# A change to a kernel

A Trainium2 kernel in raw Bass. Each change is traced through the code before it is run; then its result is given, and at the end why.

## The inputs

The reference program's inputs, by name, type and shape:

~~~text
x: float32 [4, 512, 256]
ctx_1024: float32 [4, 1601, 256]
L0_attn_Wq: float32 [256, 1024]
L0_attn_Wk: float32 [256, 1024]
L0_attn_Wv: float32 [256, 1024]
L0_attn_Wo: float32 [1024, 256]
L0_attn_bo: float32 [256]
L0_attn_rel_pos_bias: float32 [16, 256]
L0_xattn_Wq: float32 [256, 256]
L0_xattn_bq: float32 [256]
L0_xattn_Wkv: float32 [512, 256]
L0_xattn_bkv: float32 [512]
L0_xattn_q_gamma: float32 [16]
L0_xattn_k_gamma: float32 [16]
L0_ffn_classifier_weight: float32 [40, 256]
L0_ffn_e_score_correction_bias: float32 [40]
L0_ffn_gate_up_proj: float32 [40, 256, 256]
L0_ffn_down_proj: float32 [32, 256, 128]
~~~

## The kernel

This version passes the check below. Parts that the changes do not touch are left out, as marked.

~~~python
import math
from collections import namedtuple
from contextlib import ExitStack
import concourse.bass as bass
from concourse import mybir
F32 = mybir.dt.float32
F32R = mybir.dt.float32r
I32 = mybir.dt.int32
ALU = mybir.AluOpType
ACT = mybir.ActivationFunctionType
AX = mybir.AxisListType
P = 128
B, T, D = 4, 512, 256
KD = D // P
TT = T // P
H = 16
DH = 64
# ... lines 18 to 23 left out
E_ROUTED, E_ALL, TOP_K, INTER = 32, 40, 6, 128
ROUTE_SCALE = 2.5
TILES = B * TT
LN_EPS = 1e-5
RMS_EPS = 1.1920928955078125e-07
RSQRT_MAGIC = 0x5F3759DF
REGION = B * T
# ... lines 31 to 40 stand in the diff
class Chain:
    def __init__(self, eng, sem):
        self.eng, self.sem, self.n = eng, sem, 0
    def then_wait(self, ins):
        self.n += 1
        ins.then_inc(self.sem, 1)
        self.eng.wait_ge(self.sem, self.n)
def rsqrt(dve, chain, out, x, tmp, done=None):
# ... lines 49 to 51 left out
        chain.then_wait(dve.scalar_tensor_tensor(out=tmp, in0=out, scalar=-0.5, in1=out,
                                                 op0=ALU.mult, op1=ALU.mult))
        chain.then_wait(dve.tensor_tensor(tmp, tmp, x, ALU.mult))
        last = dve.scalar_tensor_tensor(out=out, in0=tmp, scalar=1.5, in1=out,
                                        op0=ALU.add, op1=ALU.mult)
# ... lines 57 to 60 left out
def layernorm(dve, chain, out, x, tiles, stats, mean_var, var, rstd, tmp, done=None):
    for t in range(tiles):
        last = dve.bn_stats(stats[:, t, :], x[:, t, :])
    chain.then_wait(last)
    for t in range(tiles):
        last = dve.bn_aggr(mean_var[:, t, :], stats[:, t, :])
# ... lines 67 to 69 left out
    for t in range(tiles):
        last = dve.tensor_scalar(out[:, t, :], x[:, t, :], mean_var[:, t, 0:1], rstd[:, t:t + 1],
                                 ALU.subtract, ALU.mult)
# ... lines 73 to 79 stand in the diff
    SLOTS = 6
    SCORES = 3
    OUTS = PAIRS + 2
    BIAS_W = T + P
    NORM_X_AT = 12
    LOAD_X_AT = 15
    ADD_BO_AT = 20
    LOAD_XN_AT = 27
    LOADS_AT = STEPS * B - 5
    HALVES_AT = STEPS * B + 3
    NORM_AT = STEPS * B + 5
    FIRST = 26 - STEPS
    LAST = STEPS * B + LOAD_X_AT + 1
    CLEARED = E_ROUTED * B * T // P // (STEPS * B)
# ... lines 94 to 113 left out
    with ExitStack() as ctx:
        def sb(name, shape, dt=F32):
            return ctx.enter_context(nc.sbuf_tensor("sa_" + name, shape, dt))
        def bank(name):
            return ctx.enter_context(nc.psum_tensor("sa_" + name, [P, 512], F32))
        def sem(name):
            return held.enter_context(nc.semaphore("sa_" + name))
# ... lines 121 to 123 left out
        wo_sb = sb("wo", [P, PAIRS, D])
        bo_row = sb("bo", [P, D])
# ... lines 126 to 144 left out
        sums = sb("sums", [P, 2 * STEPS])
        recip = sb("recip", [P, 2 * STEPS])
        blank = sb("blank", [P, ROW])
# ... lines 148 to 183 left out
        filled = sem("filled")
# ... lines 185 to 187 left out
        def wait_out(eng, f):
            if act_out[f]:
                eng.wait_ge(fill_out_act, act_out[f])
            if dve_out[f]:
                eng.wait_ge(fill_out, dve_out[f])
# ... lines 193 to 198 left out
        def pt_blocks(h, r):
            at = pt_at(h, 0, r)
# ... lines 201 to 204 left out
        def value_step(s):
            pair, at = divmod(s - LAG_PV - (TT - 1), TT)
            return (pair, at) if 0 <= pair < PAIRS * B and at in (0, 2) else None
        def run_sync(sp, first_loads):
            sp.dma_start(xn[:], x[0].rearrange("(t p) d -> p t d", p=P)).then_inc(xn_in, 16)
            sp.dma_start(ext[:, P:P + BIAS_LEN], bias_rev).then_inc(bias_in, 16)
            for n, (r, w) in enumerate(zip(raw, (wq, wk, wv))):
                sp.dma_start(r.rearrange("p (c n) -> p c n", c=KD),
                             w.rearrange("(c p) n -> p c n", p=P)).then_inc(w_in[n], 16)
                if n == 0:
                    sp.wait_ge(ext_done, 2)
                    sp.dma_start(ext_scratch, ext).then_inc(ext_out, 16)
            sp.wait_ge(ext_out, 16)
            def load_toeplitz(p):
                sp.dma_start(toeplitz[:, 2 * p:2 * p + 2, :],
                             bass.AP(ext_scratch.tensor, 2 * p * BIAS_W + 1,
                                     [[1, P], [BIAS_W, 2], [1, T]])).then_inc(toep_in[p], 16)
            load_toeplitz(0)
            sp.dma_start(x_sb[:], x[0].rearrange("(t p) d -> p t d", p=P)).then_inc(x_in, 16)
            sp.dma_start(bo_row[:], bo.partition_broadcast(P)).then_inc(bo_in, 16)
            def clear_rows(first, blocks):
                sp.dma_start(rows[1 + first * P:1 + (first + blocks) * P, :]
                             .rearrange("(n p) w -> p n w", p=P),
                             blank[:].unsqueeze(1).to_broadcast([P, blocks, ROW])).then_inc(filled, 16)
            for s in range(FIRST, LAST):
                b, i = divmod(s, STEPS)
                if 0 <= s < STEPS * B:
                    if s == 0:
# ... lines 233 to 243 stand in the diff
                    clear_rows(CLEARED * STEPS * B, 1)
                    for p in range(1, PAIRS):
                        load_toeplitz(p)
                    sp.dma_start(wo_sb[:], wo.rearrange("(c p) n -> p c n", p=P)).then_inc(wo_in, 16)
# ... lines 248 to 253 left out
                if i == LOAD_X_AT and b >= 1:
                    sp.wait_ge(fill_out, dve_out[fill_at["y", b - 1, TT - 1]])
                    sp.dma_start(x1[b - 1].rearrange("(t p) d -> p t d", p=P), x_sb[:]
                                 ).then_inc(x1_out, 16)
                    if b < B:
# ... lines 259 to 265 stand in the diff
            pool.affine_select(out=ident[:], in_=ident[:], compare_op=ALU.not_equal, fill=1.0,
                               base=0, pattern=[[-1, P]], channel_multiplier=1
                               ).then_inc(ident_ready, 1)
            pool.memset(blank[:], 0.0).then_inc(blank_ready, 1)
            pool.wait_ge(bo_in, 16)
            for s in range(STEPS * B):
                b, i = divmod(s, STEPS)
                for t in (2 * s, 2 * s + 1):
                    h, r, w = tile_of(t)
                    col = t % (2 * STEPS)
# ... lines 276 to 278 left out
                if i == ADD_BO_AT:
                    pool.wait_ge(x_in, 16 * (b + 1))
                    pool.tensor_tensor(x_sb[:], x_sb[:], bo_row[:].unsqueeze(1)
                                       .to_broadcast([P, TT, D]), ALU.add).then_inc(x_bo_ready, 1)
        def run_tensor(pe):
            def product(out, parts, chunks):
# ... lines 285 to 291 left out
            def fill(this):
# ... lines 293 to 309 left out
                elif kind == "v":
                    half, t = divmod(i, TT)
# ... lines 312 to 324 left out
            def scores(s):
# ... lines 326 to 332 left out
                for n, (u, v) in enumerate(((q_hi, k_hi), (q_hi, k_lo), (q_lo, k_hi))):
                    for a in range(2):
                        rows = slice(a * DH, (a + 1) * DH)
# ... lines 336 to 376 left out
        def run_scalar(act):
            def high(this):
# ... lines 379 to 386 left out
                elif kind == "v":
                    half, t = divmod(i, TT)
# ... lines 389 to 395 left out
            def exps(t):
# ... lines 397 to 399 left out
                act.activation(probs[:, t % SLOTS, 0:w], probs[:, t % SLOTS, 0:w], ACT.Exp,
                               bias=neg_max[:, i:i + 1], scale=-1.0,
                               accum_out=sums[:, i:i + 1]).then_inc(exp_ready, 1)
# ... lines 403 to 422 left out
        def run_vector(dve, first_halves, first_norm):
            chain = Chain(dve, dve_chain)
            def low(this):
# ... lines 426 to 437 left out
                if kind == "xt":
                    dve.tensor_tensor(xt_lo[:, i, :], pf[f % 2][:], xt_hi[:, i, :].bitcast(F32),
                                      ALU.subtract).then_inc(fill_out, 1)
                    return
                hi, lo = ((q_hi, q_lo), (k_hi, k_lo))[kind == "k"]
                dve.tensor_tensor(lo[pair % 2][:], pf[f % 2][:], hi[pair % 2][:].bitcast(F32),
                                  ALU.subtract).then_inc(fill_out, 1)
# ... lines 445 to 490 left out
            for n, (r, hi, lo) in enumerate(zip(raw, w_hi, w_lo)):
# ... lines 492 to 495 left out
                dve.tensor_tensor(lo[:].rearrange("p c n -> p (c n)"), r,
                                  hi[:].rearrange("p c n -> p (c n)").bitcast(F32),
                                  ALU.subtract).then_inc(w_ready, 1)
            for s in range(FIRST + 1, LAST):
# ... lines 500 to 510 left out
                if 0 <= s < STEPS * B:
                    dve.wait_ge(exp_ready, 2 * s + 2)
                    dve.reciprocal(recip[:, 2 * i:2 * i + 2], sums[:, 2 * i:2 * i + 2]
# ... lines 514 to 528 left out
        def weights_used(eng):
            eng.wait_ge(fill_psum, fill_at["k", B - 1, PAIRS - 1] + 1)
        def finished(eng):
# ... lines 532 to 538 stand in the diff
def cross_attention(nc, held, finished, psum_left, x1, ctx_t, wq_t, bq, wkv_t, bkv, q_gamma, k_gamma, x2, cls_t, score_bias, rows,
                    picked, sent):
    SAFE = 40.0
    ROWS = 2 * XD
# ... lines 543 to 547 left out
    LAG_PV = 2
    RING = 6
    TURNED = 3
    Q_RING = 6
# ... lines 552 to 562 stand in the diff
    CUTS = -(-KT // 2)
    CUT_AT = {4: 2, 6: 3, 12: 4, 17: 5, 21: 6}
# ... lines 565 to 569 left out
    CUT_Q_AT = [16, 29]
    LOAD_AT = {5: 4, 7: 5, 13: 6}
    LOAD_NEXT_AT = {18: 0, 22: 1, 32: 2, 34: 3}
    LOAD_X_AT = 15
    STORE_AT = 6
    NORM_X_AT = 44
# ... lines 576 to 582 stand in the diff
    ROUTE_CONSTS_AT = (B - 2, 36)
# ... lines 584 to 590 stand in the diff
    SENDS_IN_16 = 24
    WEIGHTS_AT = (B - 1, 21)
# ... lines 593 to 597 left out
    def quad(j):
        b, r = divmod(j, SLOTS)
# ... lines 600 to 602 left out
    def step_of(b, s):
        if (b, s) in ROUTE:
            return ROUTE[b, s]
# ... lines 606 to 612 left out
    act_out, dve_out, prepared, before = {}, {}, {}, {}
# ... lines 614 to 635 left out
    with ExitStack() as ctx:
        def sb(name, shape, dt=F32):
            return ctx.enter_context(nc.sbuf_tensor("xa_" + name, shape, dt))
        def sem(name):
            return held.enter_context(nc.semaphore("xa_" + name))
# ... lines 641 to 648 left out
        wq_sb = sb("wq", [P, KD, D])
# ... lines 650 to 703 left out
        at = ROUTED * TT * ROW
# ... lines 705 to 770 left out
        def wait_out(eng, f):
            if act_out[f]:
                eng.wait_ge(prep_out_act, act_out[f])
            if dve_out[f]:
                eng.wait_ge(prep_out, dve_out[f])
# ... lines 776 to 794 left out
        def run_sync(sp, first_weights):
# ... lines 796 to 799 left out
            for b in range(-1, B + 1):
                nb = b + 1
                for s in slots_of(b):
# ... lines 803 to 819 left out
                    if (b, s) in ROUTE_LOAD_AT:
# ... lines 821 to 828 left out
                        sp.dma_start(xr[r], x2[r].rearrange("(t p) d -> p t d", p=P)).then_inc(xr_in[r], 16)
# ... lines 830 to 832 left out
                    if (b, s) in ROUTE_STORE_AT:
                        r = ROUTE_STORE_AT[b, s]
                        sp.wait_ge(xr_done, r + 1)
                        sp.dma_start(x2[r].rearrange("(t p) d -> p t d", p=P), xr[r]).then_inc(xr_out, 16)
        def run_gpsimd(pool, more_consts):
            chain = Chain(pool, pool_chain)
            def cut(batch, g):
                i, n, count = (CUTS * batch + g) % 2, cut_size(g), CUTS * batch + g
                pool.wait_ge(ctx_in[i], 16 * (count // 2 + 1))
                before_b, before_g = divmod(count - 2, CUTS)
                pool.wait_ge(prep_psum, fill_of(before_b, "kv", min(2 * before_g + 1, KT - 1)) + 1)
# ... lines 844 to 854 left out
            def norm_k(batch, c):
# ... lines 856 to 858 left out
                pool.tensor_tensor(heads, heads, rms[g][0:m, i * H:(i + 1) * H].unsqueeze(2)
                                   .to_broadcast([m, H, XD]), ALU.mult).then_inc(kn_ready, 1)
                pool.wait_ge(kn_ready, batch * KT + c + 1)
            def split_k(batch, c):
                m, g, i = rows_of(c), c // 4, c % 4
                slot = (batch * KT + c) % TURNED
                if c >= TURNED:
                    pool.wait_ge(prep_psum, fill_of(batch, "kt", c - TURNED) + 1)
# ... lines 867 to 886 left out
            def numbered(dst, pattern, base, channel):
                n = math.prod(count for _, count in pattern)
                chain.then_wait(pool.iota(numbers[:, 0:n], pattern=pattern, base=base,
                                          channel_multiplier=channel))
                made = numbers[:, 0:n]
                if len(pattern) == 2:
                    made = made.rearrange("p (a b) -> p a b", b=pattern[1][1])
                chain.then_wait(pool.tensor_copy(dst, made))
# ... lines 895 to 979 left out
        def run_tensor(pe):
            def keys_values(batch, c, bank):
                m, count, i = rows_of(c), CUTS * batch + c // 2, c % 2
# ... lines 983 to 1016 left out
            def turn_q(batch, n, bank):
                half, g, part = n // 4, n // 2 % 2, (q_hi, q_lo)[n % 2]
# ... lines 1019 to 1080 left out
            def scores(j, shifted):
# ... lines 1082 to 1085 left out
                parts = [q_aug[0][:, (4 * b + g) % Q_RING, :], q_aug[1][:, (4 * b + g) % Q_RING, :]]
                if shifted:
                    parts.append(q_shift[:, g, :])
                for k, q in enumerate(parts):
                    for i in range(4):
                        rows = slice(ROWS * i, ROWS * (i + 1))
# ... lines 1092 to 1112 left out
            def largest(b):
                if b >= 1:
                    pe.wait_ge(probs_ready, 2 * SLOTS * b)
                for n in range(2 * H * TT):
                    h, t, half = n // (2 * TT), n // 2 % TT, n % 2
                    count = 2 * H * TT * b + n
                    if count >= 2:
                        pe.wait_ge(max_ready, count - 1)
                    rows = slice(ROWS * (h % 4), ROWS * (h % 4 + 1))
                    for i in range(2):
                        at = SPAN_AT[2 * half + i]
# ... lines 1124 to 1164 left out
        def run_scalar(act):
# ... lines 1166 to 1196 left out
            def high_first(s):
# ... lines 1198 to 1226 left out
                if s in CUT_Q_AT:
                    half, n = CUT_Q_AT.index(s), TT * H // 2
# ... lines 1229 to 1254 left out
        def first_halves(dve):
# ... lines 1256 to 1258 left out
            for g in range(2):
                dve.wait_ge(ct0_hi_done, g + 1)
                dve.tensor_tensor(ct_lo[g][:], raw[g][:], ct_hi[g][:].bitcast(F32),
                                  ALU.subtract).then_inc(ct_ready, 1)
# ... lines 1263 to 1274 left out
        def run_vector(dve):
# ... lines 1276 to 1316 left out
            def pick(r, logits):
                chain.then_wait(dve.tensor_reduce(tmp[:], logits, AX.X, ALU.max))
                chain.then_wait(dve.tensor_tensor(picks, logits, tmp[:].unsqueeze(2).to_broadcast([P, TT, E_ALL]),
                                                  ALU.subtract))
                dve.memset(choice[:, :, E_ALL:], HUGE).then_inc(prep_out, 1)
                first = counted[r % 2][:, 0:E_ALL]
                if r == 0:
                    last = dve.memset(first.bitcast(F32), 0.0)
                else:
                    last = dve.tensor_copy(first, counted[1 - r % 2][:, TT * E_ALL:].bitcast(F32))
                last.then_inc(shifted, 1)
            def choose(r):
# ... lines 1329 to 1331 left out
                chain.then_wait(dve.tensor_tensor(picks, picks, rstd[:].unsqueeze(2).to_broadcast([P, TT, E_ALL]),
                                                  ALU.mult))
                dve.wait_ge(router_in, 32)
                chain.then_wait(dve.tensor_tensor(choice[:, :, 0:E_ALL], picks, bias_row.unsqueeze(1)
# ... lines 1336 to 1449 left out
            def shift(b):
                for n in range(2 * H * TT):
                    h, t, half = n // (2 * TT), n // 2 % TT, n % 2
# ... lines 1453 to 1466 left out
            def low_first(s):
# ... lines 1468 to 1482 left out
                if s in CUT_Q_AT:
                    half, n = CUT_Q_AT.index(s), TT * H // 2
                    dve.wait_ge(q0_hi_done, half + 1)
# ... lines 1486 to 1492 left out
            for b in range(-1, B + 1):
# ... lines 1494 to 1499 left out
                for s in slots_of(b):
# ... lines 1501 to 1523 left out
                    if s == NORM_Q_AT:
                        chain.then_wait(dve.tensor_tensor(
                            q_heads, q_heads, rms_q[:].unsqueeze(2).to_broadcast([P, TT * H, XD]),
                            ALU.mult))
                    if s == GAIN_Q_AT:
                        dve.tensor_tensor(q_heads, q_heads, gain[:].unsqueeze(1)
                                          .to_broadcast([P, TT * H, XD]), ALU.mult
# ... lines 1531 to 1533 left out
        def through(eng):
            eng.wait_ge(x2_part, QUADS * B)
        def stored(eng):
            eng.wait_ge(xr_out, 16 * ROUTED)
        def sent_ready(eng):
# ... lines 1539 to 1545 stand in the diff
    FAR = 1.0e6
    TO_TILES = 1.5 * 2 ** 23 * P
    ZEROS = 16
    X_RING = 6
    T_RING = 3
    H_RING = 3
# ... lines 1552 to 1558 stand in the diff
    ALONE = 12
    TOKENS_AT = {48: 0, 56: 1, 64: 2}
    FIRST_WEIGHTS = 22
# ... lines 1562 to 1574 stand in the diff
        def skip(name, n=None):
            sb("skip_" + name, [P, (SKIPS[name] if n is None else n) // 4])
        def sem(name):
            return held.enter_context(nc.semaphore("mo_" + name))
# ... lines 1579 to 1584 left out
        numbers = sb("numbers", [P, E_ROUTED * TILES], I32)
# ... lines 1586 to 1589 left out
        spare_at = sb("spare_at", [P, N_TILES])
        is_late = sb("is_late", [P, 1])
# ... lines 1592 to 1599 stand in the diff
        same = sb("same", [P, TT, TOP_K, E_ALL])
        choice = sb("choice", [P, TT, E_ALL + SENTINELS])
# ... lines 1602 to 1629 left out
        found = sb("found", [P, 2])
        at_e = sb("at_e", [P, 2])
# ... lines 1632 to 1638 stand in the diff
        dest = sb("dest", [P, N_TILES], I32)
        skip("end_rows", 64)
        w_all = sb("w_all", [P, E_ROUTED * (KD * 2 * INTER + D)])
        DOWN_AT = E_ROUTED * KD * 2 * INTER
        acc = sb("acc", [P, TT * LAST, D])
# ... lines 1644 to 1647 left out
        y = [sb(f"y{i}", [P, D]) for i in range(Y_RING)]
        hit = sb("hit", [P, 2, TOP_K])
        hits = sb("hits", [P, 2, 2, TOP_K])
# ... lines 1651 to 1657 stand in the diff
        dve_chain = sem("dve_chain")
        early_psum = sem("early_psum")
# ... lines 1660 to 1680 left out
        gu_ready = sem("gu_ready")
        y_psum = sem("y_psum")
# ... lines 1683 to 1689 stand in the diff
        def tokens(c):
# ... lines 1691 to 1699 stand in the diff
            at, n = lo * KD * 2 * INTER, (hi - lo) * KD * 2 * INTER
            sp.dma_start(w_all[:, at:at + n], gate_up_p[:, at:at + n]).then_inc(w_in, 16)
# ... lines 1702 to 1714 stand in the diff
            kept.through(sp)
            load_weights(sp, FIRST_WEIGHTS, E_ROUTED)
            for i in range(2):
                at = i * E_ROUTED // 2 * D
                sp.dma_start(w_all[:, DOWN_AT + at:DOWN_AT + at + E_ROUTED // 2 * D],
                             down_p[:, at:at + E_ROUTED // 2 * D]).then_inc(w_in, 16)
            kept.stored(sp)
            sp.wait_ge(sent[0], 16 * SENT_BEFORE)
            sp.wait_ge(steer_ready, 1)
            for t in range(N_TILES):
                if t == EARLY:
                    sp.wait_ge(sent[1], 16 * TT * TOP_K)
                if t in TOKENS_AT:
# ... lines 1728 to 1761 stand in the diff
                sp.dma_start(out_v[:, CHUNK * c:CHUNK * (c + 1), :],
                             tokens(c).rearrange("p (t d) -> p t d", d=D)).then_inc(out_done, 16)
            sp.wait_ge(out_done, 16 * TILES // CHUNK)
        def more_consts(pool):
            chain = Chain(pool, pool_chain)
            def numbered(dst, pattern, base, channel):
                n = math.prod(count for _, count in pattern)
                chain.then_wait(pool.iota(numbers[:, 0:n], pattern=pattern, base=base,
                                          channel_multiplier=channel))
                made = numbers[:, 0:n]
                if len(pattern) == 2:
                    made = made.rearrange("p (a b) -> p a b", b=pattern[1][1])
                chain.then_wait(pool.tensor_copy(dst, made))
# ... lines 1775 to 1782 left out
            chain.then_wait(pool.tensor_copy(earlier_r[:], earlier[:]))
            chain.then_wait(pool.memset(region_at[:, E_ROUTED:], FAR))
# ... lines 1785 to 1794 stand in the diff
            pool.memset(caps[:, 1:2], float(E_ROUTED - 1))
            pool.memset(first_row[:, 1:2], 0.0)
            pool.nop().then_inc(const_ready, 1)
        def early_tiles(pool):
            chain = Chain(pool, early_ready)
            late = is_late[:].to_broadcast([P, E_ROUTED])
# ... lines 1801 to 1805 left out
            pool.tensor_copy(counted[:, 0, :], picked[:].bitcast(F32))
# ... lines 1807 to 1810 left out
            chain.then_wait(pool.tensor_scalar(filled_n, counts[:], TO_TILES, 1.0 / P, ALU.subtract, ALU.mult))
            held = early_n[2]
            for i in range(5):
                at = ZEROS - 2 ** i
                chain.then_wait(pool.tensor_tensor(early_n[i % 2][:, ZEROS:], held[:, ZEROS:],
                                                   held[:, at:at + E_ROUTED], ALU.add))
                held = early_n[i % 2]
            filled = held[:, ZEROS:]
            chain.then_wait(pool.tensor_scalar(taken[:], filled, float(EARLY), None, ALU.min))
            chain.then_wait(pool.tensor_tensor(swap[:], taken[:], filled, ALU.add))
            chain.then_wait(pool.tensor_scalar(swap[:], swap[:], -1.0, float(EARLY), ALU.mult, ALU.add))
            chain.then_wait(pool.tensor_tensor(swap[:], swap[:], late, ALU.mult))
            chain.then_wait(pool.tensor_tensor(early_ends[:], swap[:], filled, ALU.add))
            chain.then_wait(pool.tensor_copy(swap[:], filled_n))
            chain.then_wait(pool.tensor_tensor(swap[:, 0:E_ROUTED - 1], swap[:, 0:E_ROUTED - 1], taken[:, 1:], ALU.add))
            chain.then_wait(pool.tensor_tensor(swap[:, 0:E_ROUTED - 1], swap[:, 0:E_ROUTED - 1],
                                               taken[:, 0:E_ROUTED - 1], ALU.subtract))
            chain.then_wait(pool.tensor_tensor(swap[:], swap[:], late, ALU.mult))
            chain.then_wait(pool.tensor_tensor(swap[:], swap[:], filled_n, ALU.subtract))
# ... lines 1830 to 1832 left out
            chain.then_wait(pool.tensor_tensor(first_row[:, 0:1], first_row[:, 0:1], tile_no[:], ALU.add))
            chain.then_wait(pool.tensor_scalar(first_row[:, 0:1], first_row[:, 0:1], float(P), 1.0,
# ... lines 1835 to 1854 stand in the diff
            assert early_tiles(pool) == EARLY_STEPS
            pool.wait_ge(row_ready, 1)
            for n in range(TT * TOP_K):
                t, k = divmod(n, TOP_K)
                pool.indirect_dma_start(
                    out=rows, out_offset=bass.IndirectOffsetOnAxis(ap=place_i[:, t, k:k + 1], axis=0),
                    in_=packed[:, t, :], in_offset=None).then_inc(sent[1], 16)
# ... lines 1862 to 1864 left out
            for tile in range(2 * (TT * TOP_K - ALONE), N_TILES):
                send_tile(pool, tile)
        def run_tensor(pe):
# ... lines 1868 to 1871 left out
            kept.sent_ready(pe)
            pe.matmul(banks[:, 2, 0:E_ROUTED], ones_r[:], picked[:, 0:E_ROUTED], start=True, stop=True
                      ).then_inc(early_psum, 1)
            pe.wait_ge(kept.router_in, 32)
# ... lines 1876 to 1919 left out
            def front(t):
# ... lines 1921 to 1924 left out
                for half in range(2):
                    for c in range(KD):
                        at = c * 2 * INTER + half * INTER
# ... lines 1928 to 1996 left out
        def run_vector(dve):
# ... lines 1998 to 2016 left out
            chain.then_wait(dve.tensor_tensor(scores[:], logits, class_mean[:], ALU.subtract))
            chain.then_wait(dve.tensor_reduce(row_max[:], scores[:], AX.X, ALU.max))
            chain.then_wait(dve.tensor_tensor(scores[:], scores[:], row_max[:].unsqueeze(2)
# ... lines 2020 to 2023 left out
            dve.wait_ge(kept.router_in, 32)
# ... lines 2025 to 2028 left out
            chain.then_wait(dve.tensor_tensor(scores[:], scores[:], row_rec[:].unsqueeze(2)
                                              .to_broadcast([P, TT, E_ALL]), ALU.mult))
            chain.then_wait(dve.tensor_tensor(choice[:, :, 0:E_ALL], scores[:], kept.bias_row.unsqueeze(1)
# ... lines 2032 to 2051 left out
            chain.then_wait(dve.tensor_scalar(n_tiles, ends[:], TO_TILES, 1.0 / P, ALU.subtract, ALU.mult))
            held = all_n[2]
            for i in range(5):
                at = ZEROS - 2 ** i
                chain.then_wait(dve.tensor_tensor(all_n[i % 2][:, ZEROS:], held[:, ZEROS:],
                                                  held[:, at:at + E_ROUTED], ALU.add))
                held = all_n[i % 2]
# ... lines 2059 to 2069 left out
            dve.tensor_tensor(diag[:], ident[:].unsqueeze(1).to_broadcast([P, 2, P]),
                              at_e[:].unsqueeze(2).to_broadcast([P, 2, P]), ALU.mult).then_inc(diag_ready, 1)
# ... lines 2072 to 2075 left out
            dve.tensor_copy(steer[:], banks[0:1, 5, 0:2 * N_TILES]).then_inc(steer_ready, 1)
            chain.then_wait(dve.tensor_scalar(row_no[:], banks[:, 5, 0:N_TILES], tile_no[:], None, ALU.add))
# ... lines 2078 to 2081 left out
            chain.then_wait(dve.tensor_tensor(place[:], ranks, region_at[:].unsqueeze(1)
                                              .to_broadcast([P, TT, E_ALL]), ALU.add))
# ... lines 2084 to 2087 left out
            chain.then_wait(dve.tensor_tensor(
                same[:], place[:].unsqueeze(2).to_broadcast([P, TT, TOP_K, E_ALL]),
                six[:, :, 0:TOP_K].unsqueeze(3).to_broadcast([P, TT, TOP_K, E_ALL]), ALU.is_equal))
            chain.then_wait(dve.tensor_tensor(
                same[:], same[:], weights[:].unsqueeze(2).to_broadcast([P, TT, TOP_K, E_ALL]), ALU.mult))
            chain.then_wait(dve.tensor_tensor(meta[:, :, 0, :], six[:, :, 0:TOP_K], trash_at[:], ALU.min))
            dve.tensor_copy(place_i[:], meta[:, :, 0, :])
            dve.tensor_reduce(meta[:, :, 1, :], same[:], AX.X, ALU.add).then_inc(row_ready, 1)
            def owned(t):
# ... lines 2097 to 2106 stand in the diff
                chain.then_wait(dve.tensor_tensor(
                    hits[:], xs[:, i:i + 2, D + TOP_K:].rearrange("p t (a k) -> p t a k", k=TOP_K),
                    hit[:].unsqueeze(2).to_broadcast([P, 2, 2, TOP_K]), ALU.mult))
                chain.then_wait(dve.tensor_reduce(own[:, t:t + 2, :], hits[:], AX.X, ALU.add))
                dve.tensor_tensor(dest[:, t:t + 2], own[:, t:t + 2, 1], spare_at[:, t:t + 2], ALU.max
                                  ).then_inc(own_ready, 2)
            def gate(t):
                dve.wait_ge(silu_ready, t + 1)
                if t >= H_RING:
# ... lines 2116 to 2151 stand in the diff
    ext_scratch = nc.dram_tensor("extended_bias", (H, T + P), F32).ap()
# ... lines 2153 to 2174 stand in the diff
                own.sync(sp, first_loads)
                cross.sync(sp, first_weights)
                mixed.sync(sp)
            @block.gpsimd
            def _(pool):
                own.gpsimd(pool)
                cross.gpsimd(pool, more_consts)
                mixed.gpsimd(pool)
            @block.tensor
            def _(pe):
                own.tensor(pe)
                cross.tensor(pe)
                mixed.tensor(pe)
            @block.scalar
            def _(act):
                own.scalar(act)
                cross.scalar(act)
                mixed.scalar(act)
            @block.vector
            def _(dve):
                own.vector(dve, first_halves, first_norm)
                cross.vector(dve)
                mixed.vector(dve)
# ... lines 2198 to 2233 left out
~~~

## The check

Each version is built for the chip and then run in the instruction-level simulator with its race detector on. The run must end, and the outputs must be finite and agree with the reference within bounds. A version can fail by a data race, a semaphore race, a deadlock, NaN or inf, wrong values, a read of memory that it has not written, or a refusal by the build. The simulator fills memory that was never written with NaN and refuses most reads of bytes that still belong to an earlier tile. The race detector takes semaphore waits and drains, with what follows from them, as order. Queue order serves between TensorE's matmuls and transposes, except in the row-tile case below; on another engine it does not order a compute instruction's write after an earlier compute instruction's read, whatever the distance. It also counts as data races, when nothing orders them, two engines on one PSUM bank and 32-partition quadrant, reads included; two matmuls from different row tiles of one tiling mode into one bank and quadrant; and two Pool instructions in which different Q7 cores both read or both write the same 16 partitions, the cores being counted from each operand's start partition. A wait on an engine's compute instruction covers its earlier compute instructions. Most reads of SBUF or PSUM bytes last written under another tensor's name are refused, padding included.

## Change 1, to the kernel above

~~~diff
--- before.py
+++ after.py
@@ -31,10 +31,7 @@
 N_TILES = TILES * TOP_K + E_ROUTED
 IDLE = 1 + E_ROUTED * REGION
 TRASH = IDLE + P
-LANES = 3
-PLAIN = 80
-SPARE = P
-SLOT_ROWS = PLAIN * P
+SLOT_ROWS = N_TILES * P
 ROW = D + 3 * TOP_K
 Programs = namedtuple("Programs", "sync gpsimd tensor scalar vector")
 Kept = namedtuple("Kept", "x_sb cls bias_row router_in through stored sent_ready")
@@ -73,7 +70,7 @@
         if done is not None and t % TT == TT - 1:
             last.then_inc(done, 1)
     return last
-def self_attention(nc, held, x, wq, wk, wv, wo, bo, bias_rev, ext_scratch, x1, rows, parts, slots):
+def self_attention(nc, held, x, wq, wk, wv, wo, bo, bias_rev, ext_scratch, x1, rows, slots):
     STEPS = PAIRS * TT
     LAG_T = 2
     LAG_PV = 4
@@ -233,11 +230,8 @@
                         sp.wait_ge(blank_ready, 1)
                     sp.wait_ge(s_psum, 2 * s + 1)
                     clear_rows(CLEARED * s, CLEARED)
-                    if s < LANES * (1 + TILES):
-                        lane, n = divmod(s, 1 + TILES)
-                        sp.dma_start(parts[lane][n * P:(n + 1) * P, :], blank[:, 0:D]).then_inc(filled, 16)
-                    elif s < LANES * (1 + TILES) + TOP_K * TILES // 2:
-                        n = SLOT_ROWS + 2 * P * (s - LANES * (1 + TILES))
+                    if s < TOP_K * TILES // 2:
+                        n = SLOT_ROWS + 2 * P * s
                         sp.dma_start(slots[n:n + 2 * P, :].rearrange("(n p) d -> p n d", p=P),
                                      blank[:, 0:D].unsqueeze(1).to_broadcast([P, 2, D])).then_inc(filled, 16)
                 if s == 0:
@@ -259,7 +253,7 @@
                         sp.wait_ge(x1_out, 16 * b)
                         sp.dma_start(x_sb[:], x[b].rearrange("(t p) d -> p t d", p=P)).then_inc(x_in, 16)
             sp.wait_ge(x1_out, 16 * B)
-            sp.wait_ge(filled, 16 * (STEPS * B + 1 + LANES * (1 + TILES) + TOP_K * TILES // 2))
+            sp.wait_ge(filled, 16 * (STEPS * B + 1 + TOP_K * TILES // 2))
         def run_gpsimd(pool):
             pool.memset(ident[:], 0.0).then_inc(zeroed, 1)
             pool.wait_ge(zeroed, 1)
@@ -532,7 +526,7 @@
             eng.wait_ge(fill_psum, len(what))
             eng.wait_ge(fill_out, dve_out[-1])
             eng.wait_ge(x1_out, 16 * B)
-            eng.wait_ge(filled, 16 * (STEPS * B + 1 + LANES * (1 + TILES)))
+            eng.wait_ge(filled, 16 * (STEPS * B + 1 + TOP_K * TILES // 2))
         def psum_left(eng):
             eng.wait_ge(fill_out, dve_out[-1])
         return Programs(run_sync, run_gpsimd, run_tensor, run_scalar, run_vector), weights_used, finished, psum_left
@@ -552,11 +546,11 @@
     SPAN = 402
     SPAN_AT = [0, 400, 800, M_KEYS - SPAN]
     PLAN = [("kv", 0), ("kv", 1), ("kv", 2), ("kv", 3), ("o", 0), ("x", 0), ("x", 1), ("kv", 4),
-            ("q", 0), ("q", 1), ("kv", 5), None, ("kv", 6), ("kt", 0), ("kt", 1), ("kv", 7),
+            ("q", 0), ("q", 1), ("kv", 5), ("kv", 6), ("kv", 7), ("kt", 0), ("kt", 1), None,
             ("kt", 2), ("o", 0), ("kv", 8), ("kt", 3), ("kv", 9), ("kv", 10), ("kv", 11), ("kv", 12),
-            ("qt", 0), ("qt", 1), ("qt", 2), ("qt", 3), ("kt", 4), ("kt", 5), ("o", 0), ("kt", 6),
+            ("qt", 0), ("qt", 1), ("qt", 2), ("qt", 3), None, ("kt", 4), ("o", 0), ("kt", 5), ("kt", 6),
             ("kt", 7), ("kt", 8), ("kt", 9), ("kt", 10), ("kt", 11), ("kt", 12), ("qt", 4), ("qt", 5),
-            ("qt", 6), ("qt", 7), None, ("o", 0), None, None, None, None, None, None, None, None]
+            None, ("qt", 6), ("o", 0), None, None, None, ("qt", 7), None, None, None, None]
     RMS_AT = [4, 16, 23, 26]
     NORM_K_AT = [7, 8, 9, 10, 19, 20, 21, 22, 26, 27, 28, 29, 30]
     SPLIT_AFTER = 3
@@ -576,7 +570,7 @@
     O_AT = 4
     PRO_BANKS = [6, 7, 0, 1, 2, 3, 4, 5]
     ROUTED = B - 1
-    ROUTE = {(B - 2, 42): ("rx", 0, 0), (B - 2, 44): ("rx", 0, 1), (B - 2, 45): ("rl", 0, 0),
+    ROUTE = {(B - 2, 44): ("rx", 0, 0), (B - 2, 45): ("rx", 0, 1), (B - 2, 46): ("rl", 0, 0),
              (B - 2, 51): ("rk", 0, 0), (B - 1, 6): ("rx", 1, 0), (B - 1, 7): ("rx", 1, 1),
              (B - 1, 10): ("rl", 1, 0), (B - 1, 19): ("rk", 1, 0), (B - 1, 22): ("rx", 2, 0),
              (B - 1, 23): ("rx", 2, 1), (B - 1, 26): ("rl", 2, 0), (B - 1, 32): ("rk", 2, 0)}
@@ -584,7 +578,7 @@
     ROUTE_LOADS_AT = (B - 2, 30)
     ROUTE_LOAD_AT = {(B - 2, 30): 0, (B - 2, 32): 1, (B - 1, 16): 2}
     ROUTE_NORM_AT = {(B - 2, 38): 0, (B - 1, 1): 1, (B - 1, 17): 2}
-    ROUTE_EXP_AT = {(B - 2, 48): 0, (B - 1, 12): 1, (B - 1, 28): 2}
+    ROUTE_EXP_AT = {(B - 2, 49): 0, (B - 1, 12): 1, (B - 1, 28): 2}
     ROUTE_STORE_AT = {(B - 1, 5): 0, (B - 1, 20): 1, (B - 1, 36): 2}
     SEND_FROM = 2
     SEND_LAG = 3
@@ -1539,7 +1533,7 @@
             eng.wait_ge(row_ready, ROUTED)
         return (Programs(run_sync, run_gpsimd, run_tensor, run_scalar, run_vector), first_loads, first_halves,
                 first_norm, Kept(x_sb, cls, bias_row, router_in, through, stored, sent_ready))
-def experts(nc, held, kept, sent, x2, gate_up_p, down_p, rows, parts, slots, picked, out):
+def experts(nc, held, kept, sent, x2, gate_up_p, down_p, rows, slots, picked, out):
     SENTINELS = 2
     LAST = B - 1
     HUGE = 3.0e38
@@ -1552,7 +1546,7 @@
     W_RING = 3
     Y_RING = 16
     SCATTERS = 8
-    SUM_LOADS = TILES // 2
+    SUMMED = [n // 3 for n in range(7 * 3)] + [7, 7, 8]
     EARLY = 40
     AHEAD = 2
     SENT_BEFORE = LAST * TT * TOP_K
@@ -1562,13 +1556,6 @@
     EARLY_STEPS = 24
     SKIPS = {"x": 4096, "to_send": 4608 + 288 + 14 * D * 4 - TILES * D * 4}
     CHUNK = 2
-    SLOT_RING = 4
-    SLOT_LOADS = [(c, k) for c in range(TILES // CHUNK) for k in range(0, TOP_K, 2)]
-    SLOTS_FROM = PLAIN + 12
-    SLOT_LOAD_AT = [SLOTS_FROM + 7 * n // 5 for n in range(len(SLOT_LOADS))]
-    SLOT_ADD_AT = [t - 2 for t in SLOT_LOAD_AT]
-    LAST_TILES = range(N_TILES - LANES, N_TILES)
-    SLOT_LOADS_EACH = len(SLOT_LOADS) // SLOT_RING
     with ExitStack() as ctx:
         def sb(name, shape, dt=F32):
             return ctx.enter_context(nc.sbuf_tensor("mo_" + name, shape, dt))
@@ -1592,8 +1579,7 @@
         late_rows = sb("late_rows", [P, 1])
         caps = sb("caps", [P, 2])
         first_row = sb("first_row", [P, 2])
-        slot_base = sb("slot_base", [P, TOP_K])
-        skip("end_consts", 2400)
+        skip("end_consts", 2400 + 4 * TOP_K)
         skip("x")
         packed = sb("packed", [P, TT, ROW])
         xt = sb("xt", [P, KD, T])
@@ -1632,7 +1618,7 @@
         diag = sb("diag", [P, 2, P])
         row_no = sb("row_no", [P, N_TILES])
         steer = sb("steer", [1, 2 * N_TILES], I32)
-        slot_part = sb("slot_part", [P, SLOT_RING, 2, CHUNK * D])
+        skip("sums", TILES * D * 4)
         skip("to_send")
         xs = sb("xs", [P, X_RING, ROW])
         own = sb("own", [P, N_TILES, 2])
@@ -1651,7 +1637,6 @@
         own_x = kept.x_sb
         banks = ctx.enter_context(nc.psum_tensor("mo_banks", [P, 8, 512], F32))
         acc_in = sem("acc_in")
-        slot_added = sem("slot_added")
         w_in = sem("w_in")
         const_ready = sem("const_ready")
         pool_chain = sem("pool_chain")
@@ -1683,7 +1668,7 @@
         own_ready = sem("own_ready")
         y_ready = sem("y_ready")
         y_sent = [sem(f"y_sent{i}") for i in range(SCATTERS)]
-        parts_in = [sem(f"parts_in{i}") for i in range(SUM_LOADS)]
+        parts_in = [sem(f"parts_in{i}") for i in range(SUMMED[-1] + 1)]
         out_ready = sem("out_ready")
         out_done = sem("out_done")
         meta = packed[:, :, D:].rearrange("p t (a k) -> p t a k", k=TOP_K)
@@ -1691,9 +1676,12 @@
             t = CHUNK * c
             chunk = own_x[:, t - TT * LAST:t - TT * LAST + CHUNK, :] if t >= TT * LAST else acc[:, t:t + CHUNK, :]
             return chunk.rearrange("p t d -> p (t d)")
-        def part(c, lane, n=1):
-            at = lane * TILES * D + c * CHUNK * D
-            return w_all[:, at:at + n * CHUNK * D]
+        def pick(b, k):
+            at = (b * TOP_K + k) * TT * D
+            return w_all[:, at:at + TT * D]
+        def pick_landed(eng, b, k):
+            i = SUMMED[b * TOP_K + k]
+            eng.wait_ge(parts_in[i], 16 * SUMMED.count(i))
         def batch_tokens(b):
             return (own_x[:] if b == LAST else acc[:, TT * b:TT * (b + 1), :]).rearrange("p t d -> p (t d)")
         def load_weights(sp, lo, hi):
@@ -1702,13 +1690,7 @@
         def first_weights(sp):
             load_weights(sp, 0, FIRST_WEIGHTS // 2)
             load_weights(sp, FIRST_WEIGHTS // 2, FIRST_WEIGHTS)
-        def batch_landed(eng, n, b):
-            eng.wait_ge(parts_in[n * B + b], 16 * (1 + (SLOT_LOADS_EACH if n == 0 else 0)))
-        def chunk_landed(eng, c):
-            eng.wait_ge(parts_in[c], 16 * (2 + (SLOT_LOADS_EACH if c < B else 0)))
         slot_rows = slots[SLOT_ROWS:, :].rearrange("(k p t) d -> p k (t d)", k=TOP_K, p=P)
-        def lane_rows(lane):
-            return parts[lane][SPARE:, :].rearrange("(p t) d -> p (t d)", p=P)
         def tile_landed(eng, t):
             eng.wait_ge(y_sent[t % SCATTERS], 16 * (t // SCATTERS + 1))
         def run_sync(sp):
@@ -1728,34 +1710,18 @@
                     b = TOKENS_AT[t]
                     sp.dma_start(acc[:, TT * b:TT * (b + 1), :], x2[b].rearrange("(t p) d -> p t d", p=P)
                                  ).then_inc(acc_in, 16)
-                if t == SLOTS_FROM:
-                    for n in range(PLAIN - SCATTERS, PLAIN):
-                        tile_landed(sp, n)
-                for n, (c, k) in enumerate(SLOT_LOADS):
-                    if SLOT_LOAD_AT[n] == t:
-                        if n >= SLOT_RING:
-                            sp.wait_ge(slot_added, n - SLOT_RING + 1)
-                        sp.dma_start(slot_part[:, n % SLOT_RING, :, :],
-                                     slot_rows[:, k:k + 2, c * CHUNK * D:(c + 1) * CHUNK * D]
-                                     ).then_inc(parts_in[n % SLOT_RING], 16)
                 if t >= X_RING:
                     sp.wait_ge(t_psum, t - X_RING + 1)
                     sp.wait_ge(own_ready, t - X_RING + 1)
                 at = sp.value_load(steer[0:1, t:t + 1], min_val=1, max_val=IDLE)
                 sp.dma_start(xs[:, t % X_RING, :], rows[bass.ds(at, P), :]).then_inc(xs_in[t % X_RING], 16)
             sp.wait_ge(gu_ready, N_TILES)
-            for n, t in enumerate(LAST_TILES):
-                lane = t % LANES
+            for t in range(N_TILES - SCATTERS, N_TILES):
                 tile_landed(sp, t)
-                if n < LANES - 1:
-                    for b in range(B):
-                        sp.dma_start(part(2 * b, lane, 2), lane_rows(lane)[:, TT * b * D:TT * (b + 1) * D]
-                                     ).then_inc(parts_in[n * B + b], 16)
-                else:
-                    for c in range(TILES // CHUNK):
-                        batch_landed(sp, c // B, c % B)
-                        sp.dma_start(part(c, lane), lane_rows(lane)[:, c * CHUNK * D:(c + 1) * CHUNK * D]
-                                     ).then_inc(parts_in[c], 16)
+            for b in range(B):
+                for k in range(TOP_K):
+                    sp.dma_start(pick(b, k), slot_rows[:, k, TT * b * D:TT * (b + 1) * D]
+                                 ).then_inc(parts_in[SUMMED[b * TOP_K + k]], 16)
             out_v = out.rearrange("b (t p) d -> p (b t) d", p=P)
             for c in range(TILES // CHUNK):
                 sp.wait_ge(out_ready, c + 1)
@@ -1785,10 +1751,8 @@
             numbered(region_at[:, 0:E_ROUTED], [[REGION, E_ROUTED]], 1, 0)
             numbered(trash_at[:], [[P * TOP_K, TT], [P, TOP_K]], TRASH + TT * LAST * TOP_K * P, 1)
             numbered(spare_no[:], [[1, TT], [B * T, TOP_K]], SLOT_ROWS + TT * LAST, TILES)
-            numbered(slot_base[:], [[B * T, TOP_K]], SLOT_ROWS - SPARE, 0)
             numbered(tile_no[:], [[0, 1]], 0, 1)
-            numbered(spare_at[:, 0:PLAIN], [[P, PLAIN]], 0, 1)
-            numbered(spare_at[:, PLAIN:], [[0, N_TILES - PLAIN]], 0, 1)
+            numbered(spare_at[:], [[P, N_TILES]], 0, 1)
             chain.then_wait(pool.tensor_scalar(is_late[:], tile_no[:], float(EARLY), None, ALU.is_ge))
             pool.tensor_scalar(late_rows[:], is_late[:], -float(P), None, ALU.mult)
             pool.memset(caps[:, 0:1], float(IDLE))
@@ -1835,20 +1799,13 @@
                                                ALU.mult, ALU.add))
             return chain.n
         def send_tile(pool, t):
-            if t >= PLAIN + LANES:
-                tile_landed(pool, t - LANES)
-            elif t >= SCATTERS:
+            if t >= SCATTERS:
                 tile_landed(pool, t - SCATTERS)
             pool.wait_ge(own_ready, t + 1)
             pool.wait_ge(y_ready, t + 1)
-            if t < PLAIN:
-                pool.indirect_dma_start(
-                    out=slots, out_offset=bass.IndirectOffsetOnAxis(ap=dest[:, t:t + 1], axis=0),
-                    in_=y[t % Y_RING][:], in_offset=None).then_inc(y_sent[t % SCATTERS], 16)
-                return
             pool.indirect_dma_start(
-                out=parts[t % LANES], out_offset=bass.IndirectOffsetOnAxis(ap=dest[:, t:t + 1], axis=0),
-                in_=y[t % Y_RING][:], in_offset=None, compute_op=ALU.add).then_inc(y_sent[t % SCATTERS], 16)
+                out=slots, out_offset=bass.IndirectOffsetOnAxis(ap=dest[:, t:t + 1], axis=0),
+                in_=y[t % Y_RING][:], in_offset=None).then_inc(y_sent[t % SCATTERS], 16)
         def run_gpsimd(pool):
             kept.through(pool)
             kept.stored(pool)
@@ -2097,10 +2054,6 @@
                 i = t % X_RING
                 for n in (t, t + 1):
                     dve.wait_ge(xs_in[n % X_RING], 16 * (n // X_RING + 1))
-                if t >= PLAIN:
-                    slot_no = xs[:, i:i + 2, D + 2 * TOP_K:]
-                    dve.tensor_tensor(slot_no, slot_no, slot_base[:].unsqueeze(1).to_broadcast([P, 2, TOP_K]),
-                                      ALU.subtract)
                 chain.then_wait(dve.tensor_tensor(hit[:], xs[:, i:i + 2, D:D + TOP_K],
                                                   row_no[:, t:t + 2].unsqueeze(2).to_broadcast([P, 2, TOP_K]),
                                                   ALU.is_equal))
@@ -2116,36 +2069,27 @@
                     dve.wait_ge(y_psum, t - H_RING + 1)
                 dve.tensor_tensor(hidden_t[t % H_RING][:], banks[:, 2 + t % 2, P:2 * P], silu[t % 2][:], ALU.mult
                                   ).then_inc(h_ready, 1)
-            def add_slots(n):
-                c, i = SLOT_LOADS[n][0], n % SLOT_RING
-                dve.wait_ge(parts_in[i], 16 * (n // SLOT_RING + 1))
-                chain.then_wait(dve.tensor_tensor(tokens(c), tokens(c), slot_part[:, i, 0, :], ALU.add))
-                chain.then_wait(dve.tensor_tensor(tokens(c), tokens(c), slot_part[:, i, 1, :], ALU.add))
-                dve.nop().then_inc(slot_added, 1)
             for t in range(N_TILES):
                 if t % 2 == 0:
                     owned(t)
                 gate(t)
-                if t == SLOT_ADD_AT[0]:
-                    dve.wait_ge(acc_in, 16 * LAST)
-                for n in range(len(SLOT_LOADS)):
-                    if SLOT_ADD_AT[n] == t:
-                        add_slots(n)
             chain.then_wait(dve.tensor_reduce(zero_w[:], weights[:, :, E_ROUTED:], AX.X, ALU.add))
             for t in range(TT):
                 last = dve.scalar_tensor_tensor(out=own_x[:, t, :], in0=packed[:, t, 0:D],
                                                 scalar=zero_w[:, t:t + 1], in1=own_x[:, t, :],
                                                 op0=ALU.mult, op1=ALU.add)
             chain.then_wait(last)
-            for n, t in enumerate(LAST_TILES[:-1]):
-                for b in range(B):
-                    batch_landed(dve, n, b)
-                    last = dve.tensor_tensor(batch_tokens(b), batch_tokens(b), part(2 * b, t % LANES, 2), ALU.add)
-                chain.then_wait(last)
-            for c in range(TILES // CHUNK):
-                chunk_landed(dve, c)
-                dve.tensor_tensor(tokens(c), tokens(c), part(c, LAST_TILES[-1] % LANES), ALU.add
-                                  ).then_inc(out_ready, 1)
+            dve.wait_ge(acc_in, 16 * LAST)
+            for b in range(B):
+                for k in range(TOP_K - 1):
+                    pick_landed(dve, b, k)
+                    chain.then_wait(dve.tensor_tensor(batch_tokens(b), batch_tokens(b), pick(b, k), ALU.add))
+                pick_landed(dve, b, TOP_K - 1)
+                for half in range(TT // CHUNK):
+                    c = b * TT // CHUNK + half
+                    dve.tensor_tensor(tokens(c), tokens(c),
+                                      pick(b, TOP_K - 1)[:, half * CHUNK * D:(half + 1) * CHUNK * D], ALU.add
+                                      ).then_inc(out_ready, 1)
         return Programs(run_sync, run_gpsimd, run_tensor, run_scalar, run_vector), first_weights, more_consts
 def decoder_layer(nc, x, ctx_t, wq, wk, wv, wo, bo, bias_rev, xwq_t, xbq, xwkv_t, xbkv, q_gamma,
                   k_gamma, cls_t, score_bias, gate_up_p, down_p, out):
@@ -2153,22 +2097,21 @@
     x1 = nc.dram_tensor("x1", (B, T, D), F32).ap()
     x2 = nc.dram_tensor("x2", (B, T, D), F32).ap()
     rows = nc.dram_tensor("rows", (TRASH + TILES * TOP_K * P, ROW), F32).ap()
-    parts = [nc.dram_tensor(f"parts{i}", (SPARE + B * T, D), F32).ap() for i in range(LANES)]
     slots = nc.dram_tensor("slots", (SLOT_ROWS + TOP_K * B * T, D), F32).ap()
     with nc.sbuf_tensor("picked", [P, E_ALL], F32R) as picked, nc.semaphore("sent0") as sent0, \
             nc.semaphore("sent1") as sent1:
-        layers(nc, x, wq, wk, wv, wo, bo, bias_rev, ext_scratch, x1, rows, parts, slots, ctx_t, xwq_t, xbq, xwkv_t,
+        layers(nc, x, wq, wk, wv, wo, bo, bias_rev, ext_scratch, x1, rows, slots, ctx_t, xwq_t, xbq, xwkv_t,
                xbkv, q_gamma, k_gamma, x2, cls_t, score_bias, picked, (sent0, sent1), gate_up_p, down_p, out)
-def layers(nc, x, wq, wk, wv, wo, bo, bias_rev, ext_scratch, x1, rows, parts, slots, ctx_t, xwq_t, xbq, xwkv_t,
+def layers(nc, x, wq, wk, wv, wo, bo, bias_rev, ext_scratch, x1, rows, slots, ctx_t, xwq_t, xbq, xwkv_t,
            xbkv, q_gamma, k_gamma, x2, cls_t, score_bias, picked, sent, gate_up_p, down_p, out):
     with ExitStack() as held:
         own, weights_used, finished, psum_left = self_attention(
-            nc, held, x, wq, wk, wv, wo, bo, bias_rev, ext_scratch, x1, rows, parts, slots)
+            nc, held, x, wq, wk, wv, wo, bo, bias_rev, ext_scratch, x1, rows, slots)
         cross, first_loads, first_halves, first_norm, kept = cross_attention(
             nc, held, finished, psum_left, x1, ctx_t, xwq_t, xbq, xwkv_t, xbkv, q_gamma, k_gamma, x2, cls_t,
             score_bias, rows, picked, sent)
         mixed, first_weights, more_consts = experts(
-            nc, held, kept, sent, x2, gate_up_p, down_p, rows, parts, slots, picked, out)
+            nc, held, kept, sent, x2, gate_up_p, down_p, rows, slots, picked, out)
         with nc.Block() as block:
             @block.sync
             def _(sp):
~~~

### Trace

1. Hunks in order.
- Constants: `LANES`, `PLAIN`, `SPARE` go; `SLOT_ROWS = N_TILES * P`.
- `self_attention`: `parts` leaves the signature, and the fills of `parts` go; fills of `slots` run at `s < TOP_K * TILES // 2`; both `filled` waits change.
- `cross_attention`: `PLAN` is reordered; three `ROUTE` slots and one `ROUTE_EXP_AT` slot move.
- `experts`: `SUMMED` replaces `SUM_LOADS`; the slot-load tables go; `slot_base` and `slot_part` become skips; `slot_added` goes and `parts_in` is resized; `pick`/`pick_landed` replace `part` and the landed helpers.
- `run_sync`: slot loads go; the tail waits for eight tiles and loads 24 picks into `w_all`.
- Pool: `spare_at` is one iota; every tile scatters plainly to `slots`.
- Vector: the `slot_no` subtraction and `add_slots` go; a new final sum.
- DRAM `parts` goes, with its arguments.

2. Sizes. `TILES` = 16, so `N_TILES` = 96 + 32 = 128 and `SLOT_ROWS` = 16384. `slots` has 16384 + 12288 = 28672 rows. `spare_at` holds 128t + p, at most 16383, so no spare row is a real slot. `dest` is the max of the owned slot (at least 16384, or 0) and that spare. `numbers` has 512 columns for an iota of 128. All values are below 2^24, so fp32 keeps them exactly. Bounds close.

3. Zero fill. Are all slot rows written before they are read? With s = 0, n = 16384; s = 20 gives 21504; s = 47 gives 28416, ending at 28672. The 48 DMAs cover exactly 6 × 2048 rows. STEPS is 32 (a row of 16 heads in pairs, times four tiles), so 128 steps hold all 48. `filled` receives 128 clears, one more, and 48: 177 × 16 = 2832, which is what both waits now ask. `finished` formerly left the slot fills out; it now includes them, and all are issued by `sp` without waiting on a finisher. Closed.

4. Scatter. Tile 0 goes to `y_sent[0]`; tile 8 first waits `tile_landed(0)`, 16. Tile 64 waits tile 56 on the same semaphore, 128. Tile 127 waits tile 119, `y_sent[7]` at 240. Only one DMA is in flight per semaphore, so no two increments can satisfy one wait early. Do two scatters in flight hit one row? Each token-pick pair has its own slot, `spare_no` being base + 2048k + 16p + t, and the spare row is per tile and partition. No accumulate remains, so the three-lane order that the old `t - LANES` wait gave is not needed.

5. Is the unadjusted slot number right for t ≥ 80? The removed lines subtracted `slot_base` to turn a slot into a row of `parts`. With the destination `slots` again, the raw number is the right one. No reader of `slot_base` is printed after the removal, and `hits` still reads `xs` after its `xs_in` waits.

6. Space. `slot_part` was 4 × 2 × 512 × 4 = 16384 bytes; `skip("sums", ...)` is 16 × 256 × 4 = 16384. `slot_base` was 24 bytes and `end_consts` grows by 24. Semaphores: eight plus `slot_added` become nine. The layout does not grow.

7. `pick(b, k)` spans (6b + k) × 1024 columns; the last ends at 24 × 1024 = 24576. `w_all` is 32 × (512 + 256) = 24576 wide, an exact fit. The old parts stopped at 12288, below `DOWN_AT` = 16384, so the new loads overwrite the down weights for the first time. Suspicion: can a load overtake a down-projection read, since `gu_ready` speaks of gate and up? `sp` also waits tiles 120 to 127 landed. Tile 127's scatter follows `pool.wait_ge(y_ready, t + 1)` with 128, and y exists only once its down product has been computed. The Trainium skill's TensorE page says matmuls complete in program order, so the earlier down products are done as well. The writer of y and any copying of weights stand in lines left out, but y data depends on those reads. This closes the write-after-read.

8. Do the eight waits cover all 128 scatters before the slot reads? Each asks 16 × 16 = 256, the whole count of its semaphore. Per the skill's DMA page, the full increment means the data has landed. Yes.

9. `SUMMED` has 21 entries 0,0,0 … 6,6,6 and then 7,7,8: 24 in all, nine semaphores. Three DMAs share a semaphore, and an intermediate value would prove nothing (the same page warns of this); `pick_landed` waits 48 for indices 0 to 6, 32 for 7 and 16 for 8, each the whole total. First: b=0, k=0 waits index 0 at 48. Middle: b=2, k=0 is entry 12, index 4, at 48. Last: entry 23, index 8, at 16. No partial count is used.

10. Final sum. `acc_in` at 48 covers the three token loads; the wait that stood in the tile loop is now ahead of the first add. `own_x` is ordered by `chain.then_wait(last)`. Adds for k = 0 to 4 are each waited; the last pick is added in two halves of 512 columns, disjoint, with chunk c = 2b + half from 0 to 7. Shapes are [128, 1024], then [128, 512], all SBUF fp32 from partition 0. `out_ready` reaches 8, which the sync loop consumes one by one. `pick` is never overwritten. Closed.

11. Sync queue. With the slot loads go the `slot_added` and `tile_landed(sp, 72..79)` waits; both guarded only `slot_part` and the slot reads. The `xs` ring waits stay.

12. `PLAN`. Row lengths are 8, 8, 8, 9, 8, 11 = 52, as before. "o" stays at 4, 17, 30, 43. kv6 and kv7 move to 11 and 12: both use cut 3, made at slot 6, whose predecessor cut 1 feeds kv2 and kv3. `RMS_AT` 16 still follows kv7. kv8 stays at 18 after cut 4 at 12.

13. Could the later kt steps make a cycle? kt4 goes from 28 to 29, and kt12 to 38. `split_k` for c waits kt c−3, and kt c presumably waits split c: kt4 ← split 4 ← kt1 (14); kt7 (33) ← split 7 ← kt4 (29). Indices only fall. `fill_of` takes its numbers from fill order, so the counts should follow the new list; the builder of that table is left out. qt6 and qt7 at 42 and 47 still precede the next batch.

14. `ROUTE` in batch B−2: 44, 45, 46 and 51 must be empty in `PLAN`. Slot 43 is "o", 44 to 46 are None, 47 is qt7, 48 to 51 None. No fill is displaced. Logits to exp stays three slots. qt7 now falls between rl and rk; route 1 already has "o" at 17 between its rl 10 and rk 19, so an intervening fill is within what the counting handles. The slot of `choose` is in lines left out.

15. Forecast: no fault follows from the printed lines. The riskiest access is the pick load over the down weights, closed by `tile_landed` over the last eight tiles through `y_ready`. The remaining doubt is the reordered `PLAN` against unprinted steps. A pass is expected.

Verdict before the run: it passes the check (chance of passing: 77 in 100).

### Result

The version passed the check.

## Why change 1 passed

A near version read memory that it had not written, or went out of bounds:

~~~text
RuntimeError: Attempt to read data for sbuf tensor xa_x (id: 45) accessed memory that's potentially conflicting with
  - mo_packed (line 1561, 
~~~

From that version to this one:

~~~diff
--- before.py
+++ after.py
@@ -1580,5 +1580,5 @@
         caps = sb("caps", [P, 2])
         first_row = sb("first_row", [P, 2])
-        skip("end_consts", 2400)
+        skip("end_consts", 2400 + 4 * TOP_K)
         skip("x")
         packed = sb("packed", [P, TT, ROW])
~~~

The easiest thing to break was the address of everything declared after `slot_base`. The expert tensors are declared in order, with `skip` tensors holding places, and `skip("x")` takes `SKIPS` "x" = 4096 bytes per partition, which is `TT * D * 4`, the size of one batch of tokens. `packed` is declared right after it.

The change deletes `slot_base`, `TOP_K` fp32 values, or 24 bytes. `skip("end_consts", 2400 + 4 * TOP_K)` puts the same 24 bytes back, so `skip("x")` and `packed` keep their place.

The near version differs only by `skip("end_consts", 2400)`. Its message refuses a read of `xa_x` because the memory conflicts with `mo_packed`: `packed` moved down over the end of `xa_x`. `own_x = kept.x_sb` is likely that tensor, and the final sum still reads and writes it. The address of `xa_x`, and the exact read refused, are not printed.

The deciding rule comes from the check and the message: most reads of bytes last written under another tensor's name are refused. In the kernel before the change `slot_base` itself supplied the 24 bytes. The later swap of `slot_part` for `skip("sums", TILES * D * 4)` keeps its 16384 bytes in the same way.

The trace in hindsight. The forecast was right. Step 6 holds the deciding numbers: `slot_base` was 24 bytes and `end_consts` grows by 24. It used them only for "The layout does not grow"; the near version asked for 24 bytes less and was refused, so position, not total, was the risk. Step 15 ranked the pick load over the down weights as riskiest instead.



Step 7 rested on the unprinted writer of `y`, step 13 on the unprinted `fill_of` table and a presumed kt wait, and step 14 on the unprinted slot of `choose`. The pass settles the `PLAN` and `ROUTE` doubts for this simulator only; a chip was not run.

To carry over. When a change deletes a tensor from a hand-laid SBUF layout held by `skip` tensors over another section's live buffers, check that the place of every later tensor is kept byte for byte, and not only that the total does not grow.
